# Reordering of the layer-norm centring, the transposes and the degree/result tail across VectorE and TensorE in a GNN layer kernel

A Trainium2 kernel in raw Bass, reviewed for correctness before it was run.

## The reference

~~~python
import numpy as np
import jax
import jax.numpy as jnp
def _softmax(x, axis=-1):
    return jax.nn.softmax(x, axis=axis)
def _gelu(x):
    return jax.nn.gelu(x, approximate=True)
def _silu(x):
    return jax.nn.silu(x)
def _sigmoid(x):
    return jax.nn.sigmoid(x)
def _layernorm(x, axis=-1, eps=1e-05):
    m = jnp.mean(x, axis=axis, keepdims=True)
    v = jnp.var(x, axis=axis, keepdims=True)
    return (x - m) / jnp.sqrt(v + eps)
def _scatter_add(tgt, idx, src, axis=0):
    return tgt.at[idx].add(src)
def _segment_sum(src, seg, n):
    return jax.ops.segment_sum(src, seg, n)
kernel_name = 'mk_gnn_preln_d1_gnn_r32_3ea862'
def setup_inputs(seed: int=0):
    np.random.seed(seed)
    _w = jnp.asarray
    def _rec_inputs():
        import jax
        import jax.numpy as jnp
        _gk = jax.random.key(seed)
        x = -0.0002928 + 1 * jax.random.normal(jax.random.fold_in(_gk, 1), (512, 256), jnp.float32)
        _s = jax.random.randint(jax.random.fold_in(_gk, 2), (8192,), 0, 512, jnp.int32)
        _d = jax.random.randint(jax.random.fold_in(_gk, 3), (8192,), 0, 512, jnp.int32)
        _loop = jnp.arange(512, dtype=jnp.int32)
        src = jnp.concatenate([_s, _d, _loop])
        dst = jnp.concatenate([_d, _s, _loop])
        _o = jnp.argsort(dst, stable=True)
        src = src[_o]
        dst = dst[_o]
        return (x, src, dst)
    x, src, dst = _rec_inputs()
    def _L0_gnn_setup():
        import jax, jax.numpy as jnp
        import numpy as np
        N_NODES = 512
        N_EDGES = 8192
        D_IN = 256
        D_OUT = 256
        key = jax.random.key(seed)
        k1, k2, k3, k4 = jax.random.split(key, 4)
        x = jax.random.normal(k1, (N_NODES, D_IN), dtype=jnp.float32)
        edge_index = jax.random.randint(k2, (2, N_EDGES), 0, N_NODES, dtype=jnp.int64)
        limit = float(np.sqrt(6.0 / (D_IN + D_OUT)))
        W = jax.random.uniform(k3, (D_OUT, D_IN), minval=-limit, maxval=limit, dtype=jnp.float32)
        B = jax.random.normal(k4, (D_OUT, D_IN), dtype=jnp.float32) * 0.02
        return {'x': x, 'edge_index': edge_index, 'W': W, 'B': B}
    _L0_gnn_all = _L0_gnn_setup()
    _L0_gnn_in = {k: v for k, v in _L0_gnn_all.items() if k in ('W', 'B')}
    del _L0_gnn_all
    return {'x': x, 'src': src, 'dst': dst, 'L0_gnn_W': _L0_gnn_in['W'], 'L0_gnn_B': _L0_gnn_in['B']}
def reference(x, src, dst, L0_gnn_W, L0_gnn_B):
    import jax
    import jax.numpy as jnp
    def _L0_gnn_ref(x, edge_index, W, B):
        import jax, jax.numpy as jnp
        import numpy as np
        N_NODES = 512
        N_EDGES = 8192
        D_IN = 256
        D_OUT = 256
        N = x.shape[0]
        src = edge_index[0]
        dst = edge_index[1]
        A = jnp.zeros((N, N), dtype=x.dtype).at[dst, src].set(1.0)
        deg = jnp.bincount(dst, length=N).astype(x.dtype)
        inv_deg = 1.0 / jnp.where(deg == 0, 1.0, deg)
        propagated = inv_deg[:, None] * (A @ x)
        return propagated @ W.T + x @ B.T
    edge_index = jnp.stack([src, dst])
    h = jnp.maximum(_layernorm(x, axis=-1), 0.0)
    x = x + _L0_gnn_ref(h, edge_index, L0_gnn_W, L0_gnn_B)
    return x
_drawn_inputs = setup_inputs
def setup_inputs(seed=0):
    import zlib
    import numpy as np
    out = dict(_drawn_inputs(seed))
    spreads = {}
    factors = {}
    for name, (base, spread) in spreads.items():
        noise = np.random.default_rng([zlib.crc32(name.encode()), seed]).standard_normal(out[name].shape)
        drawn = base * np.exp(spread * noise) if base else spread * noise
        out[name] = jnp.asarray(drawn.astype(out[name].dtype))
    for name, factor in factors.items():
        out[name] = (out[name] * factor).astype(out[name].dtype)
    return out
~~~

## The kernel before

This version passed the check below.

~~~python
import math
import concourse.bass as bass
import concourse.mybir as mybir
P = 128
N = 512
D = 256
E = 16896
KB = N // P
T = E // P
FC = D // P
COLS = P * KB
EPS = 1e-5
CHUNKS = [3, 6, 9] + [12] * 8 + [9, 6, 3]
STARTS = [sum(CHUNKS[:c]) for c in range(len(CHUNKS) + 1)]
CLEARS = 2
SPREAD = 3.5
def centre(t):
    return (P * t + P / 2) * N / E
def width(c):
    at = [(t + 0.5) / T for t in range(STARTS[c], STARTS[c + 1])]
    stray = max((E - N) ** 0.5 * N / E * (s * (1 - s)) ** 0.5 for s in at)
    return 2 * math.ceil(P * N / E / 2 + 1 + SPREAD * (stray + 0.3))
WIDTHS = [width(c) for c in range(len(CHUNKS))]
RUNS = [(STARTS[c], STARTS[e], w) for c, e, w in (
    (c, next((e for e in range(c, len(WIDTHS)) if WIDTHS[e] != w), len(WIDTHS)), w)
    for c, w in enumerate(WIDTHS) if c == 0 or WIDTHS[c - 1] != w)]
LO_AT = [sum(n * w * KB for n, w in zip(CHUNKS[:c], WIDTHS)) for c in range(len(CHUNKS) + 1)]
def chunk_of(t):
    return max(c for c in range(len(CHUNKS)) if STARTS[c] <= t)
def window(t):
    w = WIDTHS[chunk_of(t)]
    return min(max(round(centre(t) - w / 2), 0), N - w), w
LAST_TILE = [max(t for t in range(T) if window(t)[0] < P * (k + 1)) for k in range(KB)]
def build(nc, edges, x, wb, out):
    fp32, bf16, i32, i16 = mybir.dt.float32, mybir.dt.bfloat16, mybir.dt.int32, mybir.dt.int16
    ALU, ACT, AX = mybir.AluOpType, mybir.ActivationFunctionType, mybir.AxisListType
    sb = lambda name, shape, dt: nc.alloc_sbuf_tensor(name, shape, dt)
    pb = lambda name: nc.alloc_psum_tensor(name, [P, COLS], fp32)
    sem = lambda name: nc.alloc_semaphore(name)
    zeros = sb("zeros", [P, COLS], bf16)
    ones = sb("ones", [P, P], fp32)
    ident = sb("ident", [P, P], fp32)
    iota = sb("iota", [P, P], i16)
    iota_all = sb("iota_all", [P, KB * COLS], i16)
    base_i = sb("base_i", [P, T], i32)
    base = sb("base", [P, T], fp32)
    half = sb("half", [P, KB], fp32)
    ed = sb("ed", [P, 2, T], i32)
    lo = sb("lo", [P, T], i16)
    hi2 = sb("hi2", [P, T, 2], i16)
    rel2 = sb("rel2", [P, T, 2], i16)
    key = sb("key", [P, T], fp32)
    off = sb("off", [P, 2, T], fp32)
    unread = sb("unread", [P, 2, T], bf16)
    n_out = sb("n_out", [P, 1], fp32)
    bad = sb("bad", [1, 1], i32)
    hi_hot = sb("hi_hot", [P, T, P], bf16)
    lo_hot = sb("lo_hot", [P, LO_AT[-1]], bf16)
    lo_full = sb("lo_full", [P, KB * COLS], bf16)
    xs = sb("xs", [P, KB, D], fp32)
    xz = sb("xz", [P, KB, D], fp32)
    wbs = sb("wbs", [P, FC, 2 * D], fp32)
    scratch = sb("scratch", [P, 2 * KB, D], bf16)
    nmean = sb("nmean", [P, KB], fp32)
    vsum = sb("vsum", [P, KB], fp32)
    var = sb("var", [P, KB], fp32)
    rstd = sb("rstd", [P, KB], fp32)
    g = sb("g", [P, KB, D], fp32)
    gT = sb("gT", [P, FC, N], fp32)
    parts = [sb(f"y{i}", [P, KB, D], fp32) for i in range(3)]
    upper = [t[:, :, :].bitcast(bf16).rearrange("p k (d h) -> p k d h", h=2)[:, :, :, 1] for t in parts]
    cnt = sb("cnt", [P, KB, COLS], fp32)
    adj = sb("adj", [P, KB, P, KB], bf16)
    pairs = sb("pairs", [P, KB, P, 2], fp32)
    dsum = sb("dsum", [P, KB, P], fp32)
    degc = sb("degc", [P, KB], fp32)
    inv = sb("inv", [P, KB], fp32)
    res = sb("res", [P, KB, D], fp32)
    bank = [pb(f"bank{k}") for k in range(KB)]
    py = [pb(f"py{j}") for j in range(2)]
    pz = [pb(f"pz{j}") for j in range(2)]
    s_x, s_e, s_w = [sem("x01_loaded"), sem("x23_loaded")], sem("edges_loaded"), sem("weights_loaded")
    s_zero, s_iota, s_ident, s_basei, s_half = (sem(n) for n in (
        "zeros_ready", "iota_ready", "ident_ready", "base_iota", "half_ready"))
    s_prep, s_rel, s_hi, s_lo = (sem(n) for n in ("dve_prep", "rel_ready", "hi_ready", "lo_ready"))
    s_off, s_nout = sem("outside_steps"), sem("n_out_ready")
    s_mean, s_g, s_sq, s_var, s_rstd = (sem(n) for n in (
        "mean_ready", "g_ready", "square_ready", "var_ready", "rstd_ready"))
    s_gt, s_gtc, s_y, s_yc, s_y1, s_y2, s_z, s_xz = (sem(n) for n in (
        "gT_in_psum", "gT_ready", "y_in_psum", "y_ready", "y_first_rest",
        "y_second_rest", "z_in_psum", "xz_ready"))
    s_counts, s_cnt, s_adj, s_prod, s_deg, s_inv, s_res, s_out = (sem(n) for n in (
        "counts_in_psum", "counts_ready", "adj_ready", "product_in_psum",
        "degrees_clamped", "inv_ready", "result_ready", "out_written"))
    s_dsum = [sem("degree_sums"), sem("degree_sums_3")]
    s_pair, s_degp = sem("degree_pairs"), sem("degrees_in_psum")
    s_bp, s_bad, s_full, s_used, s_iall = (sem(n) for n in (
        "bad_in_psum", "bad_ready", "full_window_ready", "full_window_used", "iota_all_ready"))
    xv = x.rearrange("(k p) f -> p k f", p=P)
    ov = out.rearrange("(k p) f -> p k f", p=P)
    wv = wb.rearrange("(c p) f -> p c f", p=P)
    with nc.Block() as block:
        @block.sync
        def _(sp):
            sp.dma_start(ed[:, :, :], edges).then_inc(s_e, 16)
            sp.dma_start(xs[:, 2:KB, :], xv[:, 2:KB, :]).then_inc(s_x[1], 16)
            sp.dma_start(wbs[:, :, :], wv).then_inc(s_w, 16)
            def store(k, rnd):
                sp.wait_ge(s_res, rnd * KB + k + 1)
                sp.dma_start(ov[:, k, :], res[:, k, :]).then_inc(s_out, 16)
            for k in range(KB):
                store(k, 0)
            sp.wait_ge(s_out, 16 * KB)
            sp.wait_ge(s_bad, 1)
            with sp.If(sp.value_load(bad[0:1, 0:1], min_val=0, max_val=E) > 0):
                for k in range(KB):
                    store(k, 1)
                sp.wait_ge(s_out, 32 * KB)
        @block.gpsimd
        def _(pool):
            pool.memset(zeros[:, :], 0.0).then_inc(s_zero, 1)
            pool.iota(base_i[:, :], [[P, T]], base=P // 2, channel_multiplier=0).then_inc(s_basei, 1)
            pool.iota(iota[:, :], [[1, P]], base=0, channel_multiplier=0,
                      allow_small_or_imprecise_dtypes=True).then_inc(s_iota, 1)
            pool.memset(ones[:, :], 1.0).then_inc(s_ident, 1)
            pool.memset(half[:, :], -0.5).then_inc(s_half, 1)
            pool.wait_ge(s_ident, 1)
            pool.affine_select(ident[:, :], ones[:, :], [[-1, P]], ALU.is_equal, 0.0, base=0,
                               channel_multiplier=1).then_inc(s_ident, 1)
            pool.wait_ge(s_rel, 1)
            for a, z, w in RUNS:
                pool.tensor_scalar(off[:, 0, a:z], rel2[:, a:z, 0], w * KB - 1.0, w * KB - 1.0,
                                   ALU.max, ALU.subtract)
            pool.tensor_scalar(off[:, 1, :], rel2[:, :, 0], 0.0, -1.0, ALU.min,
                               ALU.mult).then_inc(s_off, 1)
            pool.wait_ge(s_sq, KB)
            pool.tensor_scalar(var[:, :], vsum[:, :], 1.0 / D, EPS, ALU.mult, ALU.add).then_inc(s_var, 1)
            pool.wait_ge(s_var, 1)
            pool.wait_ge(s_half, 1)
            pool.tensor_tensor(rstd[:, :], var[:, :], half[:, :], ALU.pow).then_inc(s_rstd, 1)
            def split(i, pair):
                ks = slice(2 * pair, 2 * pair + 2)
                pool.tensor_tensor(parts[i + 1][:, ks, :], parts[i][:, ks, :], upper[i][:, ks, :],
                                   ALU.subtract).then_inc((s_y1, s_y2)[i], 1)
            def degree_sum(k, rnd):
                pool.wait_ge(s_cnt, rnd * KB + k + 1)
                if rnd:
                    pool.wait_ge(s_prod, KB)
                c = cnt[:, k, :].rearrange("p (d r) -> p d r", r=KB)
                pool.tensor_tensor(pairs[:, k, :, :], c[:, :, 0:2], c[:, :, 2:4], ALU.add).then_inc(s_pair, 1)
                pool.wait_ge(s_pair, rnd * (KB - 1) + k + 1)
                pool.tensor_tensor(dsum[:, k, :], pairs[:, k, :, 0], pairs[:, k, :, 1],
                                   ALU.add).then_inc(s_dsum[k == KB - 1], 1)
            for pair in range(2):
                pool.wait_ge(s_yc, 2 * pair + 2)
                split(0, pair)
                pool.wait_ge(s_y1, pair + 1)
                split(1, pair)
            for k in range(KB - 1):
                degree_sum(k, 0)
            pool.wait_ge(s_bad, 1)
            with pool.If(pool.value_load(bad[0:1, 0:1], min_val=0, max_val=E) > 0):
                pool.iota(iota_all[:, :], [[1, KB * COLS]], base=0, channel_multiplier=0,
                          allow_small_or_imprecise_dtypes=True).then_inc(s_iall, 1)
                for k in range(KB):
                    degree_sum(k, 1)
        @block.scalar
        def _(act):
            act.dma_start(xs[:, 0:2, :], xv[:, 0:2, :]).then_inc(s_x[0], 16)
            for k in range(KB):
                act.wait_ge(s_x[k // 2], 16)
                act.activation(scratch[:, k, :], xs[:, k, :], ACT.Copy, scale=-1.0 / D,
                               accum_out=nmean[:, k:k + 1]).then_inc(s_mean, 1)
            def squares(k):
                act.wait_ge(s_mean, k + 1)
                act.activation(scratch[:, KB + k, :], xs[:, k, :], ACT.Square, bias=nmean[:, k:k + 1],
                               accum_out=vsum[:, k:k + 1]).then_inc(s_sq, 1)
            def gt_out(j):
                act.wait_ge(s_gt, j + 1)
                act.activation(gT[:, j, :], py[j][:, :], ACT.Copy).then_inc(s_gtc, 1)
            def y_out(k):
                act.wait_ge(s_y, k // 2 + 1)
                act.activation(parts[0][:, k, :], py[k // 2][:, k % 2 * D:k % 2 * D + D], ACT.Copy,
                               scale=rstd[:, k:k + 1]).then_inc(s_yc, 1)
            def counts_out(k, rnd):
                if rnd:
                    act.wait_ge(s_used, T + 1)
                    act.wait_ge(s_prod, KB)
                else:
                    act.wait_ge(s_counts, k + 1)
                act.activation(cnt[:, k, :], bank[k][:, :], ACT.Copy).then_inc(s_cnt, 1)
                act.activation(adj[:, k, :, :].rearrange("p d r -> p (d r)"), bank[k][:, :],
                               ACT.Sign).then_inc(s_adj, 1)
            squares(0)
            squares(1)
            gt_out(0)
            gt_out(1)
            squares(2)
            squares(3)
            act.wait_ge(s_off, 1)
            act.activation(unread[:, :, :], off[:, :, :], ACT.Copy, accum_out=n_out[:, :]).then_inc(s_nout, 1)
            act.wait_ge(s_rstd, 1)
            y_out(0)
            y_out(1)
            y_out(2)
            y_out(3)
            act.wait_ge(s_bp, 1)
            act.activation(bad[0:1, 0:1], pz[0][0:1, 0:1], ACT.Copy).then_inc(s_bad, 1)
            for k in range(KB):
                counts_out(k, 0)
            act.wait_ge(s_bad, 1)
            with act.If(act.value_load(bad[0:1, 0:1], min_val=0, max_val=E) > 0):
                for k in range(KB):
                    counts_out(k, 1)
        @block.vector
        def _(dve):
            dve.wait_ge(s_basei, 1)
            for a, z, w in RUNS:
                last = dve.tensor_scalar(base_i[:, a:z], base_i[:, a:z], N / E, -w / 2.0,
                                         ALU.mult, ALU.add)
            last.then_inc(s_prep, 1)
            dve.wait_ge(s_prep, 1)
            dve.tensor_scalar(base[:, :], base_i[:, :], 0.0, float(N - WIDTHS[-1]),
                              ALU.max, ALU.min).then_inc(s_prep, 1)
            dve.wait_ge(s_prep, 2)
            dve.tensor_scalar(base[:, :], base[:, :], float(KB), None, ALU.mult).then_inc(s_prep, 1)
            dve.wait_ge(s_e, 16)
            low = ed[:, :, :].bitcast(i16).rearrange("p a (t h) -> p a t h", h=2)[:, 0, :, 0]
            dve.tensor_scalar(lo[:, :], low, P.bit_length() - 1, None,
                              ALU.logical_shift_right).then_inc(s_prep, 1)
            dve.tensor_scalar(hi2[:, :, :], low[:, :, None].to_broadcast([P, T, 2]), P - 1, None,
                              ALU.bitwise_and).then_inc(s_prep, 1)
            dve.wait_ge(s_prep, 4)
            dve.scalar_tensor_tensor(key[:, :], ed[:, 1, :], float(KB), lo[:, :],
                                     ALU.mult, ALU.add).then_inc(s_prep, 1)
            dve.wait_ge(s_iota, 1)
            def one_hot(c, out, idx, width):
                a, n, h = STARTS[c], CHUNKS[c], width // 2
                o = out.rearrange("p (t h two) -> p t h two", h=h, two=2)
                i0 = iota[:, 0:width].rearrange("p (h two) -> p h two", two=2)[:, None, :, :] \
                    .to_broadcast([P, n, h, 2])
                i1 = idx[:, a:a + n, None, :].to_broadcast([P, n, h, 2])
                return dve.tensor_tensor(o, i0, i1, ALU.is_equal)
            def hi_one_hot(c):
                one_hot(c, hi_hot[:, STARTS[c]:STARTS[c + 1], :].rearrange("p t h -> p (t h)"),
                        hi2, P).then_inc(s_hi, 1)
            def lo_one_hot(c):
                one_hot(c, lo_hot[:, LO_AT[c]:LO_AT[c + 1]], rel2, WIDTHS[c] * KB).then_inc(s_lo, 1)
            def residual(k):
                dve.wait_ge(s_rstd, 1)
                dve.wait_ge(s_z, k // 2 + 1)
                dve.scalar_tensor_tensor(xz[:, k, :], pz[k // 2][:, k % 2 * D:k % 2 * D + D],
                                         rstd[:, k:k + 1], xs[:, k, :], ALU.mult,
                                         ALU.add).then_inc(s_xz, 1)
            def degree_sum(k):
                dve.wait_ge(s_cnt, k + 1)
                dve.tensor_reduce(dsum[:, k, :], cnt[:, k, :].rearrange("p (d r) -> p d r", r=KB),
                                  AX.X, ALU.add).then_inc(s_dsum[1], 1)
            def clamp(k, rnd):
                dve.wait_ge(s_degp, rnd * KB + k + 1)
                dve.tensor_scalar(degc[:, k:k + 1], py[k % 2][:, k:k + 1], 1.0, None,
                                  ALU.max).then_inc(s_deg, 1)
            def inverse(k, rnd):
                dve.wait_ge(s_deg, rnd * KB + k + 1)
                dve.reciprocal(inv[:, k:k + 1], degc[:, k:k + 1]).then_inc(s_inv, 1)
            def result(k, rnd):
                n = rnd * KB + k
                dve.wait_ge(s_prod, n + 1)
                dve.wait_ge(s_inv, n + 1)
                dve.wait_ge(s_xz, k + 1)
                if rnd:
                    dve.wait_ge(s_out, 16 * KB)
                dve.scalar_tensor_tensor(res[:, k, :], bank[k][:, 0:D], inv[:, k:k + 1],
                                         xz[:, k, :], ALU.mult, ALU.add).then_inc(s_res, 1)
            dve.wait_ge(s_prep, 5)
            hi_one_hot(0)
            dve.wait_ge(s_prep, 6)
            dve.tensor_tensor(rel2[:, :, :], key[:, :, None].to_broadcast([P, T, 2]),
                              base[:, :, None].to_broadcast([P, T, 2]), ALU.subtract).then_inc(s_rel, 1)
            hi_one_hot(1)
            dve.wait_ge(s_rel, 1)
            lo_one_hot(0)
            lo_one_hot(1)
            for k in range(KB):
                dve.wait_ge(s_mean, k + 1)
                dve.tensor_scalar(g[:, k, :], xs[:, k, :], nmean[:, k:k + 1], 0.0, ALU.add,
                                  ALU.max).then_inc(s_g, 1)
            for c in range(2, len(CHUNKS)):
                hi_one_hot(c)
                lo_one_hot(c)
            clamp(0, 0)
            residual(0)
            inverse(0, 0)
            residual(1)
            result(0, 0)
            clamp(1, 0)
            residual(2)
            inverse(1, 0)
            degree_sum(KB - 1)
            result(1, 0)
            clamp(2, 0)
            residual(3)
            inverse(2, 0)
            result(2, 0)
            clamp(3, 0)
            inverse(3, 0)
            result(3, 0)
            with dve.If(dve.value_load(bad[0:1, 0:1], min_val=0, max_val=E) > 0):
                dve.wait_ge(s_iall, 1)
                with dve.Fori(0, T) as t:
                    dve.wait_ge(s_used, t + 1)
                    dve.tensor_scalar(lo_full[:, :], iota_all[:, :], key[:, bass.ds(t, 1)], None,
                                      ALU.is_equal).then_inc(s_full, 1)
                for k in range(KB):
                    clamp(k, 1)
                    inverse(k, 1)
                    result(k, 1)
        @block.tensor
        def _(pe):
            def clear_counts():
                for k in range(KB):
                    pe.matmul(bank[k][:, :], zeros[:, 0:P], zeros[:, :], start=True, stop=False,
                              skip_group_check=True)
            def tile(t):
                c, (b, w) = chunk_of(t), window(t)
                at = LO_AT[c] + (t - STARTS[c]) * w * KB
                cut = min(w, (b // P + 1) * P - b)
                for d0, d1 in ((0, cut), (cut, w)):
                    if d0 < d1:
                        k, c0 = (b + d0) // P, (b + d0) % P * KB
                        last = pe.matmul(bank[k][:, c0:c0 + (d1 - d0) * KB], hi_hot[:, t, :],
                                         lo_hot[:, at + d0 * KB:at + d1 * KB], start=False,
                                         stop=False, skip_group_check=True)
                if t in LAST_TILE:
                    last.then_inc(s_counts, 1)
            def transposes(j):
                for k in range(KB):
                    if j == 0:
                        pe.wait_ge(s_g, k + 1)
                    m = pe.transpose(py[j][:, k * P:(k + 1) * P], g[:, k, j * P:(j + 1) * P], ident[:, :])
                m.then_inc(s_gt, 1)
            def dense(pair, ps, half, done):
                for j in range(FC):
                    pe.wait_ge(s_gtc, j + 1)
                    for k in (2 * pair, 2 * pair + 1):
                        m = pe.matmul(ps[pair][:, k % 2 * D:k % 2 * D + D], gT[:, j, k * P:(k + 1) * P],
                                      wbs[:, j, half * D:half * D + D], start=(j == 0 and k % 2 == 0),
                                      stop=(j == FC - 1 and k % 2 == 1), skip_group_check=True)
                m.then_inc(done, 1)
            def sum_outside():
                pe.wait_ge(s_nout, 1)
                pe.matmul(pz[0][0:1, 0:1], n_out[:, :], ones[:, 0:1], start=True, stop=True).then_inc(s_bp, 1)
            def degrees(k, rnd):
                n = rnd * KB + k
                if k < KB - 1:
                    pe.wait_ge(s_dsum[0], rnd * (KB - 1) + k + 1)
                else:
                    pe.wait_ge(s_dsum[1], rnd + 1)
                if n >= 2:
                    pe.wait_ge(s_deg, n - 1)
                pe.matmul(py[k % 2][:, k:k + 1], dsum[:, k, :], ones[:, 0:1], start=True,
                          stop=True).then_inc(s_degp, 1)
            def product(k, rnd, parts=range(3)):
                n = rnd * KB + k
                pe.wait_ge(s_adj, n + 1)
                for i in parts:
                    for r in range(KB):
                        if r % 2 == 0:
                            pe.wait_ge((s_yc, s_y1, s_y2)[i], (r + 2, r // 2 + 1)[i > 0])
                        m = pe.matmul(bank[k][:, 0:D], adj[:, k, :, r], upper[i][:, r, :],
                                      start=(i == 0 and r == 0), stop=(i == 2 and r == KB - 1))
                if i == 2:
                    m.then_inc(s_prod, 1)
            def tiles(*chunks):
                for c in chunks:
                    pe.wait_ge(s_hi, c + 1)
                    pe.wait_ge(s_lo, c + 1)
                    for t in range(STARTS[c], STARTS[c + 1]):
                        tile(t)
            pe.wait_ge(s_zero, 1)
            for _ in range(CLEARS):
                clear_counts()
            tiles(0, 1)
            pe.wait_ge(s_ident, 2)
            transposes(0)
            transposes(1)
            tiles(2)
            pe.wait_ge(s_w, 16)
            dense(0, py, 0, s_y)
            tiles(3)
            dense(1, py, 0, s_y)
            tiles(4)
            sum_outside()
            tiles(5)
            pe.wait_ge(s_bad, 1)
            dense(0, pz, 1, s_z)
            tiles(6)
            dense(1, pz, 1, s_z)
            tiles(7, 8)
            product(0, 0)
            tiles(9)
            degrees(0, 0)
            product(1, 0)
            tiles(10)
            degrees(1, 0)
            tiles(11, 12, 13)
            product(2, 0)
            degrees(2, 0)
            product(3, 0, range(1))
            degrees(3, 0)
            product(3, 0, range(1, 3))
            pe.wait_ge(s_bad, 1)
            with pe.If(pe.value_load(bad[0:1, 0:1], min_val=0, max_val=E) > 0):
                pe.wait_ge(s_res, KB)
                clear_counts()
                pe.nop().then_inc(s_used, 1)
                with pe.Fori(0, T) as t:
                    pe.wait_ge(s_full, t + 1)
                    for k in range(KB):
                        m = pe.matmul(bank[k][:, :], hi_hot[:, bass.ds(t, 1), :].rearrange("p a b -> p (a b)"),
                                      lo_full[:, k * COLS:(k + 1) * COLS], start=False,
                                      stop=False, skip_group_check=True)
                    m.then_inc(s_used, 1)
                for k in range(KB):
                    product(k, 1)
                    degrees(k, 1)
def kernel(**inputs):
    import numpy as np
    import concourse.bacc as bacc
    from concourse.bass_utils import run_bass_kernel_spmd
    x = np.ascontiguousarray(inputs["x"])
    w, b = np.asarray(inputs["L0_gnn_W"]), np.asarray(inputs["L0_gnn_B"])
    arrays = {
        "edges": np.ascontiguousarray(np.stack(
            [np.asarray(inputs[n]).reshape(T, P).T for n in ("src", "dst")], axis=1)),
        "x": x,
        "wb": np.ascontiguousarray(np.concatenate([w.T, b.T], axis=1)),
    }
    nc = bacc.Bacc("TRN2", target_bir_lowering=False, num_devices=1)
    aps = [nc.dram_tensor(n, a.shape, mybir.dt.from_np(a.dtype), kind="ExternalInput").ap()
           for n, a in arrays.items()]
    out = nc.dram_tensor("out", (N, D), mybir.dt.float32, kind="ExternalOutput").ap()
    build(nc, *aps, out)
    return run_bass_kernel_spmd(nc, [arrays], core_ids=[0]).results[0]["out"]
~~~

## The change

The change brings the layer-norm branch forward. VectorE computes each centred, rectified block `g[:, k, :]` between the first one-hot builds instead of after them. TensorE transposes each block as soon as it arrives, between the first tiles of the edge-count accumulation. At the tail, the last two degree clamps and reciprocals are issued before the last two results, so that only the final products remain to be waited on. The arithmetic is meant to stay the same.

~~~diff
--- before.py
+++ after.py
@@ -240,8 +240,12 @@
                 i0 = iota[:, 0:width].rearrange("p (h two) -> p h two", two=2)[:, None, :, :] \
                     .to_broadcast([P, n, h, 2])
                 i1 = idx[:, a:a + n, None, :].to_broadcast([P, n, h, 2])
                 return dve.tensor_tensor(o, i0, i1, ALU.is_equal)
+            def centred(k):
+                dve.wait_ge(s_mean, k + 1)
+                dve.tensor_scalar(g[:, k, :], xs[:, k, :], nmean[:, k:k + 1], 0.0, ALU.add,
+                                  ALU.max).then_inc(s_g, 1)
             def hi_one_hot(c):
                 one_hot(c, hi_hot[:, STARTS[c]:STARTS[c + 1], :].rearrange("p t h -> p (t h)"),
                         hi2, P).then_inc(s_hi, 1)
             def lo_one_hot(c):
@@ -276,16 +280,16 @@
             hi_one_hot(0)
             dve.wait_ge(s_prep, 6)
             dve.tensor_tensor(rel2[:, :, :], key[:, :, None].to_broadcast([P, T, 2]),
                               base[:, :, None].to_broadcast([P, T, 2]), ALU.subtract).then_inc(s_rel, 1)
-            hi_one_hot(1)
+            centred(0)
             dve.wait_ge(s_rel, 1)
             lo_one_hot(0)
+            centred(1)
+            hi_one_hot(1)
+            centred(2)
             lo_one_hot(1)
-            for k in range(KB):
-                dve.wait_ge(s_mean, k + 1)
-                dve.tensor_scalar(g[:, k, :], xs[:, k, :], nmean[:, k:k + 1], 0.0, ALU.add,
-                                  ALU.max).then_inc(s_g, 1)
+            centred(3)
             for c in range(2, len(CHUNKS)):
                 hi_one_hot(c)
                 lo_one_hot(c)
             clamp(0, 0)
@@ -299,12 +303,12 @@
             degree_sum(KB - 1)
             result(1, 0)
             clamp(2, 0)
             residual(3)
+            clamp(3, 0)
             inverse(2, 0)
+            inverse(3, 0)
             result(2, 0)
-            clamp(3, 0)
-            inverse(3, 0)
             result(3, 0)
             with dve.If(dve.value_load(bad[0:1, 0:1], min_val=0, max_val=E) > 0):
                 dve.wait_ge(s_iall, 1)
                 with dve.Fori(0, T) as t:
@@ -332,14 +336,14 @@
                                          lo_hot[:, at + d0 * KB:at + d1 * KB], start=False,
                                          stop=False, skip_group_check=True)
                 if t in LAST_TILE:
                     last.then_inc(s_counts, 1)
-            def transposes(j):
-                for k in range(KB):
-                    if j == 0:
-                        pe.wait_ge(s_g, k + 1)
+            def transposes(k):
+                pe.wait_ge(s_g, k + 1)
+                for j in range(FC):
                     m = pe.transpose(py[j][:, k * P:(k + 1) * P], g[:, k, j * P:(j + 1) * P], ident[:, :])
-                m.then_inc(s_gt, 1)
+                    if k == KB - 1:
+                        m.then_inc(s_gt, 1)
             def dense(pair, ps, half, done):
                 for j in range(FC):
                     pe.wait_ge(s_gtc, j + 1)
                     for k in (2 * pair, 2 * pair + 1):
@@ -379,12 +383,15 @@
                         tile(t)
             pe.wait_ge(s_zero, 1)
             for _ in range(CLEARS):
                 clear_counts()
-            tiles(0, 1)
             pe.wait_ge(s_ident, 2)
             transposes(0)
+            tiles(0)
             transposes(1)
+            transposes(2)
+            tiles(1)
+            transposes(3)
             tiles(2)
             pe.wait_ge(s_w, 16)
             dense(0, py, 0, s_y)
             tiles(3)
~~~

## The check

The check is the build for the chip, then a run in the instruction-level simulator with its race detector on. The run must end, and the outputs must be finite and agree with the reference within bounds. The ways it can end:

A. it passes
B. a data race: two accesses to the same memory (SBUF, PSUM or DRAM) that nothing orders, a PSUM bank conflict among them
C. a semaphore race: a wait that different increments can meet, or an increment or clear that is not ordered with a wait and can change what the wait sees
D. deadlock or hang: instructions wait on each other for ever, whether the build finds the cycle, the simulator stops, or the run times out
E. NaN or inf turns up in an output or on the way
F. wrong values: finite, but they differ from the reference by more than the check allows
G. a read of memory that was never written or still holds another tile's data, or an access out of bounds
H. the build refuses the kernel: no space, an operand or instruction that the hardware rules do not allow, or a check of the builder such as low-precision accumulation
I. the chip stops the program with an error

## The review, before the run

**Transposes and `s_gt` (largest change).** `transposes(k)` now loops over `j` inside and writes `py[0]` and `py[1]` alternately.
- Only `k == KB - 1` increments `s_gt`: once after `py[0]` and once after `py[1]`. The total is 2, as before.
- `gt_out(0)` waits for 1. At that point all four 128-column pieces of `py[0]` have been issued on TensorE before the increment, and matmuls complete in program order.
- `gt_out(1)` waits for 2, which covers `py[1]` in the same way. While ScalarE reads `py[0]`, the only transpose left writes `py[1]`, a different bank.
- The eight PSUM tensors take one bank each. A transpose therefore cannot clear written-bits in `bank[k]`, where the count groups stay open across the interleaving.
- Several transposes with their own flags shared one bank before as well, and nothing accumulates there.

**Reuse of `py`.** `dense(0, py, ...)` writes `py[0]` after `s_gtc >= 1`. `dense(1, py, ...)` comes after `dense(0)` has waited for `s_gtc >= 2`, so both transposed copies have been read.

**Start-up waits between VectorE and TensorE.**
- VectorE order is hi(0), rel2, centred(0), lo(0), centred(1), hi(1), centred(2), lo(1), centred(3).
- TensorE order is transposes(0) (`s_g` 1), tiles(0) (`s_hi` 1, `s_lo` 1), transposes(1) (`s_g` 2), transposes(2) (`s_g` 3), tiles(1) (`s_hi` 2, `s_lo` 2), transposes(3) (`s_g` 4).
- VectorE waits only on `s_mean`, `s_rel` and earlier preparation in this stretch. The four mean activations come first on ScalarE and need only the x DMAs, so there is no cycle.
- `pe.wait_ge(s_ident, 2)` moved ahead of the tiles. GpSimd reaches the `affine_select` without needing TensorE.
- ScalarE's `gt_out(0)` sits before `squares(2)`. It waits on transposes(3), which needs nothing later from ScalarE.

**Data orders on VectorE.**
- `centred(k)` waits `s_mean >= k + 1`. This orders both `nmean` and, through ScalarE's wait on `s_x`, the loaded `xs`.
- `lo_one_hot(0)` still follows `dve.wait_ge(s_rel, 1)`.
- `hi_one_hot(1)` still follows `s_prep >= 5`, which covers `hi2`.
- `g`, `hi_hot` and `lo_hot` each have one writer, and TensorE reads them after `s_g`, `s_hi` and `s_lo`.

**Tail (the place that deserves the least trust).** `clamp(3, 0)` now stands before `inverse(2, 0)` and `result(2, 0)`, so it must not wait on them.
- It waits for `s_degp >= 4`, from `degrees(3, 0)`.
- That needs `s_dsum[1] >= 1`, from VectorE's `degree_sum(KB - 1)`, issued earlier. It also needs `s_deg >= 2`, from clamp(0) and clamp(1), also earlier.
- Ahead of it on TensorE, `degrees(2, 0)` needs `s_deg >= 1`. `product(3, 0, range(1))` needs `s_adj >= 4` and the y parts. None of these needs `s_res`, so there is no cycle.
- `inverse(2)` waits `s_deg >= 3` and `inverse(3)` waits 4. Clamps still issue in the order 0, 1, 2, 3, so each value keeps its meaning. `result(2)` and `result(3)` wait `s_inv` 3 and 4.
- `degrees(3)` writes `py[1]` only after clamp(1) has read it. `clamp(2)` may be reading `py[0]` then, which is another bank.

**Repair path.** Its code is unchanged. Its counts start from `s_deg`, `s_inv`, `s_degp` and `s_res` all at 4, and these totals did not move. VectorE's `value_load(bad...)` is still ordered through `s_z`, since TensorE waits `s_bad` before `dense(0, pz, ...)`.

**Semaphore ownership.** `s_g`, `s_deg` and `s_inv` are raised by VectorE alone, and `s_gt` and `s_degp` by TensorE alone. No wait can be met by competing increments.

**Shapes, build and numerics.** No operand, shape or dtype changed. The tile order into each count bank is the same (3 + 6 + 9 + 96 + 18 = 132 tiles), and the dense and product orders are also the same, so the values should match the previous version.

Chances: A 0.95, B 0.015, C 0.01, D 0.01, E 0.002, F 0.005, G 0.003, H 0.004, I 0.001.
Forecast: A.

## The result

The version passed the check.

## Which parts matter

Each of these was run through the same check:

- the change without its part at lines 280 to 287 (from `hi_one_hot(1)`) of the kernel before: passed the check
- the change without its part at lines 336 to 341 (from `def transposes(j):`) of the kernel before: was refused by the build ("IndexError: list index out of range /   line 450, in kernel: build(nc, *aps, out) /   line 322, in build: @block.tensor")

## Why

**Increments of `s_gt`.** ScalarE waits for 1 in `gt_out(0)` and for 2 in `gt_out(1)`. With `for j in range(FC)` now innermost, `if k == KB - 1: m.then_inc(s_gt, 1)` fires once after the last piece of `py[0]` and once after the last piece of `py[1]`. The three earlier blocks were issued before it on the same engine. The Trainium skill's TensorE page says matmuls complete in program order, so the first increment covers all of `py[0]`.

Two slips would break this (neither run). With the `if` dropped, the count would reach 2 after the first block, and `gt_out(0)` could copy up to 384 columns of `py[0]` not yet written in this pass. With the increment, still under the `if`, placed once after the `j` loop, `gt_out(1)` would wait for a second increment that never comes. Behind it, `dense(0, py, 0, s_y)` would wait for `s_gtc` 2.

**Definition and calls.** The run without the new `transposes` shows that this part cannot be left out alone. The old body takes `j`, while the new calls pass 0 to 3. `transposes(2)` would index `py[2]` in a list of two, which agrees with the printed `IndexError: list index out of range`. That is a Python error while the kernel is being built. It says nothing about races or counts.

**Start-up order between VectorE and TensorE.** TensorE waits for `s_g` 1, `s_hi`/`s_lo` 1, `s_g` 2 and 3, `s_hi`/`s_lo` 2, then `s_g` 4. In this stretch VectorE waits only on `s_mean`, `s_rel` and `s_prep`, none of which TensorE raises; the four mean activations behind `s_mean` come first on ScalarE and wait on the x loads alone. VectorE therefore gets through, and TensorE's waits are met however the `g` blocks and the one-hot builds that follow `rel2` are interleaved, if each kind keeps its own order. The run that kept the old VectorE order (both one-hot pairs, then the four `g` blocks) passed with the new TensorE order. The interleaving on VectorE is therefore not what keeps the kernel correct.

**Open count groups.** Transposes now fall at more points between tiles whose matmuls use `start=False` into `bank[k]`. Each PSUM tensor is `[P, COLS]` fp32, that is 512 × 4 = 2048 bytes or one bank, and 4 + 2 + 2 = 8 tensors fill the eight banks. A transpose into `py` cannot clear written-bits of `bank[k]`.

**Tail.** `clamp(3, 0)` now stands before `inverse(2, 0)` and both last results, and waits for `s_degp` 4. `degrees(3, 0)` raises it after `s_dsum[1]` 1 and `s_deg` 2. VectorE supplies both earlier, through `degree_sum(KB - 1)`, `clamp(0, 0)` and `clamp(1, 0)`. Nothing on TensorE before `degrees(3, 0)` needs `s_res` in the first round.

A slip here (not run) would be to issue `clamp(3, 0)` before `degree_sum(KB - 1)`. On VectorE the clamp would come first and the sum behind it. TensorE's `degrees(3, 0)` would wait for that sum while the clamp waited for TensorE.

The clamps still issue as 0, 1, 2, 3. Each wait on `s_deg` in `inverse` and in `degrees` therefore still means the same blocks are done.

**Not settled.** The tail reorder was never left out on its own. No run shows whether the repair branch under `bad > 0` was taken; its code is untouched, and the first-round totals it starts from are unchanged. No timing is shown.

## On a chip

Nothing shown says whether the new order is faster on a chip, or how far the actual engine timings differ from the simulator's. By the Trainium skill's PSUM page, two engines in one bank and quadrant at once raise an error and spoil data; the code's semaphores keep ScalarE and VectorE reads of `py` apart from TensorE writes to the same bank, but no chip run is shown.

## The review in hindsight

The forecast was right. The deciding step was to count `s_gt` under the swapped loops ("once after `py[0]` and once after `py[1]`. The total is 2, as before") and match it to the two waits in `gt_out`.

The start-up argument, that VectorE waits on nothing from TensorE there, is borne out by the run with the old VectorE order, which also passed. The tail was named as least trusted and closed by tracing `s_degp` 4 back to work VectorE had already issued. No run isolates that part, so there the trace stands with the pass of the whole version.

One small gap is that the review did not say that the new `transposes` signature and its four calls must change together. The build refusal shows that they must.

## What to carry to other kernels

When two nested loops are swapped, count again the increments that sat at the end of the old inner loop, and match each to what its waiter reads. When a helper's argument changes meaning, check every call against the lists it indexes; here the old body under the new calls failed in the build. When instructions move between two engines' streams, list each engine's waits in order: if one engine waits on nothing from the other in that stretch, directly or through a third engine, its order there cannot close a cycle between the two. Check then that each count waited for still stands for the same data.
